# A change to a kernel

A Trainium2 kernel in raw Bass. Each change is traced through the code before it is run; then its result is given, and at the end why.

## The inputs

From the reference program:

~~~python
kernel_name = 'mk_vit_tower_postln_d2_tok_img1024_r4_194d34'
~~~

The reference program's inputs, by name, type and shape:

~~~text
x: float32 [8, 256, 64, 2]
L0_tok_log_dt: float32 [256]
L0_tok_inv_A_real: float32 [256, 64]
L0_tok_A_imag: float32 [256, 64]
L0_tok_B_ri: float32 [256, 64, 2]
L0_attn_Wqkv: float32 [256, 768]
L0_attn_Wout: float32 [256, 256]
L0_attn_head_scales: float32 [8]
L0_attn_head_dirs: float32 [8, 3]
L0_ffn_ln_g: float32 [256]
L0_ffn_ln_b: float32 [256]
L0_ffn_wq: float32 [256, 256]
L0_ffn_wk: float32 [256, 256]
L0_ffn_wv: float32 [256, 256]
L0_ffn_wo: float32 [256, 256]
L0_ffn_gate_w: float32 [8, 256]
L0_ffn_w1: float32 [8, 256, 1024]
L0_ffn_b1: float32 [8, 1024]
L0_ffn_w2: float32 [8, 1024, 256]
L0_ffn_b2: float32 [8, 256]
L1_attn_Wq: float32 [256, 128]
L1_attn_Wk: float32 [256, 128]
L1_attn_Wv: float32 [256, 256]
L1_attn_Wgk1: float32 [256, 16]
L1_attn_Wgk2: float32 [16, 128]
L1_attn_bgk2: float32 [128]
L1_attn_Wg: float32 [256, 256]
L1_attn_Wo: float32 [256, 256]
L1_attn_gw: float32 [64]
L1_ffn_W1: float32 [8, 256, 1024]
L1_ffn_b1: float32 [8, 1024]
L1_ffn_W2: float32 [8, 1024, 256]
L1_ffn_b2: float32 [8, 256]
L1_ffn_Wg: float32 [256, 8]
L1_ffn_bg: float32 [8]
~~~

## The kernel

This version passes the check below. Parts that the changes do not touch are left out, as marked.

~~~python
import numpy as np
from contextlib import ExitStack
import concourse.bass as bass
from concourse import mybir
fp32 = mybir.dt.float32
f32r = mybir.dt.float32r
bf16 = mybir.dt.bfloat16
i32 = mybir.dt.int32
u32 = mybir.dt.uint32
ALU = mybir.AluOpType
ACT = mybir.ActivationFunctionType
AX = mybir.AxisListType
P = 128
B, T, D = 8, 256, 256
N_STATE = 64
DC = D // P
LN_EPS = 1e-5
NEG = -1e30
class Counted:
    def __init__(self, eng, sem):
        self.eng, self.sem, self.n = eng, sem, 0
    def mark(self, ins):
        self.n += 1
        ins.then_inc(self.sem, 1)
        return ins
    def step(self, ins):
        self.mark(ins)
        self.eng.wait_ge(self.sem, self.n)
    def sync(self):
        if self.n:
            self.eng.wait_ge(self.sem, self.n)
class Weights:
    def __init__(self, nc, ctx, whole, io):
        def sb(name, shape):
            return ctx.enter_context(nc.sbuf_tensor(name, shape, fp32))
        def rows_view(ap):
            return ap.rearrange("(c p) n -> p c n", p=P)
        self.loaded = whole.enter_context(nc.semaphore("weights_loaded"))
# ... lines 39 to 71 left out
class Constants:
    PARTS = {"q_hi": (0, 2), "q_lo": (1, 3), "k_hi": (0, 3), "k_lo": (1, 2)}
    N_POOL, N_ONES = 12, 5
    def __init__(self, nc, ctx, whole):
        def sb(name, shape, dt=fp32):
            return ctx.enter_context(nc.sbuf_tensor(name, shape, dt))
        self.in_place, self.ready = whole.enter_context(nc.semaphore("c_in_place")), whole.enter_context(nc.semaphore("c_ready"))
        self.ones_col, self.steps = whole.enter_context(nc.semaphore("c_ones_col")), whole.enter_context(nc.semaphore("c_steps"))
# ... lines 80 to 90 left out
    def by_pool(self, pool, g, ident):
# ... lines 92 to 102 left out
        g.affine_select(out=self.mask_s[:, :], in_=self.mask_s[:, :], compare_op=ALU.is_ge, fill=NEG,
                        base=0, pattern=[[-1, P]], channel_multiplier=1).then_inc(done, 1)
        g.affine_select(out=self.mask_t[:, :], in_=self.mask_t[:, :], compare_op=ALU.is_ge, fill=NEG,
                        base=0, pattern=[[1, P]], channel_multiplier=-1).then_inc(done, 1)
        g.affine_select(out=self.mask_g[:, :], in_=self.mask_g[:, :], compare_op=ALU.is_ge, fill=0.0,
                        base=0, pattern=[[1, P]], channel_multiplier=-1).then_inc(done, 1)
# ... lines 109 to 113 left out
    def by_vector(self, dve, v, ident, wt):
# ... lines 115 to 141 left out
        dve.sem_inc(self.ready, 1)
def s4_tokens(nc, ctx, whole, x, log_dt, inv_a_real, a_imag, b_ri, h0, ident, xs, weights, consts):
    CH, HF, NB, NA = B, T // P, 64, 4
    HP, GT = P, 32
    GROUPS = ((0, 32), (32, 32), (64, 32), (96, 16), (112, 16))
    NG = len(GROUPS)
# ... lines 148 to 152 left out
    def sb(name, shape, dt=fp32):
        return ctx.enter_context(nc.sbuf_tensor(name, shape, dt))
# ... lines 155 to 158 left out
    exi = sb("s4_exi", [P, 2 + HF * N_STATE], i32)
# ... lines 160 to 172 left out
    p8 = sb("s4_p8", [P, 2, HP, N8])
    pt1, pt2 = sb("s4_pt1", [P, 2, GT, CH, NA]), sb("s4_pt2", [P, 2, GT, CH, NA])
    out = [sb(f"s4_out{i}", [P, TI, NB]) for i in range(4)]
    ps = [ctx.enter_context(nc.psum_tensor(f"s4_ps{i}", [P, 512], fp32)) for i in range(5)]
    second = ctx.enter_context(nc.psum_tensor("s4_second", [P, 1024], fp32))
    ps_out = ps[3:5]
    def factor(k):
# ... lines 180 to 186 stand in the diff
    banks_full, copied = sem("s4_banks_full"), sem("s4_copied")
    factors, eighths, heads_in = sem("s4_factors"), sem("s4_eighths"), sem("s4_heads_in")
    discrete, da_turned = sem("s4_discrete"), sem("s4_da_turned")
    stored = [sem(f"s4_stored{i}") for i in range(4)]
    steps, psteps, constants = sem("s4_steps"), sem("s4_psteps"), sem("s4_constants")
    NLOAD = 4
    NT = 2 * CH
    def cmul(v, s, temps, dst, src, d):
        u, w = temps
        s.mark(v.tensor_tensor(u[0], src[0], d[0], ALU.mult))
        s.mark(v.tensor_tensor(w[0], src[1], d[1], ALU.mult))
        s.mark(v.tensor_tensor(u[1], src[0], d[1], ALU.mult))
        s.step(v.tensor_tensor(w[1], src[1], d[0], ALU.mult))
        s.mark(v.tensor_tensor(dst[0], u[0], w[0], ALU.subtract))
        s.step(v.tensor_tensor(dst[1], u[1], w[1], ALU.add))
    def powers_of(v, s, dst, src, d, tokens, n):
        shp = [P, tokens, n]
        dr, di = (d[:, i, :].unsqueeze(2).to_broadcast(shp) for i in range(2))
        u = [t1[:, i, 0:tokens * n].rearrange("p (t n) -> p t n", n=n) for i in range(2)]
        w = second[:, 0:tokens * n].rearrange("p (t n) -> p t n", n=n)
        s.mark(v.tensor_tensor(u[0], src[0], dr, ALU.mult))
        s.mark(v.tensor_tensor(u[1], src[0], di, ALU.mult))
# ... lines 209 to 212 left out
    with nc.Block() as block:
        @block.sync
        def _(sp):
            sp.dma_start(ea[:, 0:HF], log_dt).then_inc(loaded, 16)
            sp.dma_start(ea[:, HF:].rearrange("p (f n) -> p f n", f=HF),
                         inv_a_real.rearrange("(f p) n -> p f n", p=P)).then_inc(loaded, 16)
            sp.dma_start(aim[:, :, :], a_imag.rearrange("(f p) n -> p f n", p=P)).then_inc(loaded, 16)
            sp.dma_start(bin_[:, :, :, :], b_ri.rearrange("(f p) n r -> p f n r", p=P)).then_inc(loaded, 16)
            for f in range(HF):
                sp.dma_start(xin[:, :, f].rearrange("p c n r -> p c (n r)"),
                             x[:, f * P:(f + 1) * P].rearrange("c p n r -> p c (n r)")).then_inc(x_loaded, 16)
            for dst, src in weights.loads:
                sp.dma_start(dst, src).then_inc(weights.loaded, 16)
            for n in range(HF * NG - 1):
                g, f = n // HF, n % HF
                sp.wait_ge(copied, n + 1)
                for j in range(J):
                    ti = GROUPS[g][1] // J
                    t0 = f * P + GROUPS[g][0] + j * ti
                    sp.dma_start(h0[t0:t0 + ti].rearrange("t c (a b) -> (c a) t b", b=NB),
                                 out[n % 4][j * M:(j + 1) * M, 0:ti, :]).then_inc(stored[n % 4], 16)
            for k in range(4):
                sp.wait_ge(stored[k], 16 * J * len(range(k, NG * HF, 4)))
        @block.gpsimd
        def _(pool):
            nc.gpsimd.memset(ident[:, :], 0.0).then_inc(constants, 1)
            pool.wait_ge(constants, 1)
            nc.gpsimd.affine_select(out=ident[:, :], in_=ident[:, :], compare_op=ALU.not_equal, fill=1.0,
                                    base=0, pattern=[[-1, P]], channel_multiplier=1).then_inc(constants, 1)
            g_ = nc.gpsimd
            s = Counted(pool, psteps)
            nc.gpsimd.memset(zero[:, :], 0.0).then_inc(constants, 1)
# ... lines 245 to 251 stand in the diff
                cmul(g_, s, [[t[:, i, :, 0:n] for i in range(2)] for t in (bt1, bt2)],
                     [bs[:, i, :, n:2 * n] for i in range(2)], [bs[:, i, :, 0:n] for i in range(2)],
                     [dk[k][:, i, :].unsqueeze(2).to_broadcast([P, HP, n]) for i in range(2)])
            pool.wait_ge(columns, 4)
            for g in range(NG):
                tok, count = tokens_of(g), GROUPS[g][1]
                shape = [P, count, CH, NA]
# ... lines 259 to 261 left out
                cmul(g_, s, [[t[:, i, 0:count] for i in range(2)] for t in (pt1, pt2)],
                     [cs[g % 2][:, i, 0:count] for i in range(2)],
                     [xT[:, i, :, tok].rearrange("p c t -> p t c").unsqueeze(3).to_broadcast(shape) for i in range(2)],
                     [bs[:, i, tok, :].unsqueeze(2).to_broadcast(shape) for i in range(2)])
                pool.sem_inc(strides, 1)
            consts.by_pool(pool, g_, ident)
            pool.wait_ge(zeroed, 16)
        @block.vector
        def _(dve):
# ... lines 271 to 301 left out
            dve.sem_inc(discrete, 1)
# ... lines 303 to 306 left out
            dve.sem_inc(squares, 1)
            for k in range(7):
# ... lines 309 to 313 left out
                dve.sem_inc(squares, 1)
# ... lines 315 to 320 left out
            dve.sem_inc(eighths, 1)
            dve.wait_ge(factors, 6)
            for g in range(NG):
# ... lines 324 to 326 left out
                for k in range(3, 6):
# ... lines 328 to 330 left out
                    base = [p8[:, i, tok, :] if k == 3 else pg[:, i, :, 0:n] for i in range(2)]
                    powers_of(v, s, [pg[:, i, :, n:2 * n] for i in range(2)], base, factor(k)[:, :, tok], count, n)
                dve.sem_inc(powers, 1)
# ... lines 334 to 336 left out
        def _(act):
# ... lines 338 to 362 left out
            for g in range(NG):
# ... lines 364 to 368 left out
                for f in range(HF):
                    n = HF * g + f
                    if n >= 4:
                        act.wait_ge(stored[n % 4], 16 * J * (n // 4))
# ... lines 373 to 378 left out
            for j in range(J):
                ti = GROUPS[-1][1] // J
                t0 = P + GROUPS[-1][0] + j * ti
                act.dma_start(h0[t0:t0 + ti].rearrange("t c (a b) -> (c a) t b", b=NB),
                              out[n % 4][j * M:(j + 1) * M, 0:ti, :]).then_inc(stored[n % 4], 16)
        @block.tensor
        def _(pe):
# ... lines 386 to 405 left out
            for g in range(NG):
# ... lines 407 to 411 left out
                for i in range(ti):
                    for part in range(2):
                        for j in range(J):
                            t = j * ti + i
                            for f in range(HF):
                                rows = slice(64 * f, 64 * f + 64)
# ... lines 418 to 423 left out
class Signals:
    def __init__(self, nc, ctx, prefix):
        self.nc, self.ctx, self.prefix, self.all = nc, ctx, prefix, {}
    def __call__(self, name):
        if name not in self.all:
            self.all[name] = self.ctx.enter_context(self.nc.semaphore(f"{self.prefix}_{name}"))
# ... lines 430 to 435 left out
def rsqrt_steps(s, v, x, y, a):
    s.step(v.tensor_scalar(y.bitcast(i32), x.bitcast(i32), 1, None, ALU.logical_shift_right))
    s.step(v.tensor_scalar(y.bitcast(i32), y.bitcast(i32), -1.0, float(0x5F3759DF), ALU.mult, ALU.add))
    for _ in range(3):
        s.step(v.scalar_tensor_tensor(a, y, -0.5, y, ALU.mult, ALU.mult))
        s.step(v.tensor_tensor(a, a, x, ALU.mult))
        s.step(v.scalar_tensor_tensor(y, a, 1.5, y, ALU.add, ALU.mult))
PAIRS = B // 2
NTB = 4
# ... lines 445 to 447 left out
E_IT = 2
# ... lines 449 to 455 left out
        self.kind, self.pair, self.local, self.index = kind, pair, local, index
# ... lines 457 to 462 left out
        self.row = 32 * (self.head % 4)
# ... lines 464 to 471 left out
class Plan:
# ... lines 473 to 505 left out
    def __init__(self):
        self.units, self.slots = [], []
        self.base, self.start = {}, {}
        work = {"x": [], "a": [], "b": []}
        for item in self.X_ORDER:
# ... lines 511 to 514 left out
            kind, pair = item
            self.base[kind, pair], self.start[kind, pair] = len(self.units), len(self.slots)
            for local in range(0, 16 if kind == "X0" else 64, 2):
                two = [Unit(kind, pair, local + i, len(self.units) + i, self.base[kind, pair]) for i in range(2)]
# ... lines 519 to 574 left out
        self.order, self.tickets = [], []
# ... lines 576 to 614 left out
    def two(self, slot, lag):
        at = slot - lag
        return self.slots[at] if 0 <= at < len(self.slots) else ()
    def last(self, slot, lag):
        two = self.two(slot, lag)
# ... lines 620 to 652 left out
def main_loop(nc, ctx, whole, io, h0, x3, ident, weights, consts):
    plan = Plan()
    uses = BankUses(plan.tickets)
    def sb(name, shape, dt=fp32, c=ctx):
        return c.enter_context(nc.sbuf_tensor(name, shape, dt))
# ... lines 658 to 666 left out
    stats = {s: sb("stats_" + s, [P, NTB, 6]) for s in "ab"}
    mv = {s: sb("mv_" + s, [P, NTB, 2]) for s in "ab"}
    rs = {s: [sb(f"rs{i}_{s}", [P, 16]) for i in range(3)] for s in "ab"}
# ... lines 670 to 673 left out
    acc = [sb(f"acc{i}", [P, T]) for i in range(2)]
# ... lines 675 to 683 left out
    b2b = sb("b2b", [P, E_IT, D])
# ... lines 685 to 702 left out
    ps = [scores_ps[:, 0, :], scores_ps[:, 1, :], turned_ps[:, 0, :], turned_ps[:, 1, :]] + \
        [ctx.enter_context(nc.psum_tensor(f"ps{i}", [P, 512], fp32)) for i in range(4, 8)]
    sg = Signals(nc, ctx, "m")
# ... lines 706 to 726 left out
    def _(sp):
# ... lines 728 to 747 left out
        def x_stream():
            for s in range(len(plan.slots)):
                if s == plan.start["X0", 1] + 7 + AV_LAG:
                    sp.wait_ge(sg("av_done"), plan.base["X0", 1] + 16)
# ... lines 752 to 770 left out
        def y1a(p):
# ... lines 772 to 777 left out
            if more:
                sp.wait_ge(sg("b2_used"), p + 1)
# ... lines 780 to 787 left out
        def y1b(p):
            yield from pause(22)
            sp.wait_ge(sg("h3"), p + 1)
# ... lines 791 to 798 left out
        sp.dma_start(b1r[:, :], io["L0_ffn_b1"].rearrange("e (c p) -> (e c) p", p=P)).then_inc(sg("b1_in"), 16)
        load_b2(0)
        plan.weave(x_stream(), a_stream(), b_stream())
        sp.wait_ge(sg("x3_out"), 32 * PAIRS)
# ... lines 803 to 824 left out
    def _(pe):
# ... lines 826 to 877 left out
        def add_maxima(v):
            r = slice(v.row, v.row + 32)
            bank, rows, which = ps[2 + v.index % 2], mrow[r, v.group % 2, :], pick[r, v.lane, :]
# ... lines 881 to 901 left out
        def values(u):
            k = u.step
            if k:
                pe.wait_ge(sg("acc"), k)
# ... lines 906 to 910 left out
            for kt in range(2):
                for i in range(u.quad):
                    w = plan.units[u.index - u.quad + 1 + i]
                    rows = ps[4][i * w.vw:(i + 1) * w.vw]
# ... lines 915 to 922 left out
        def outputs_t(u):
            pe.wait_ge(sg("acc"), u.step + 1)
# ... lines 925 to 971 left out
        def features(name, p, w, side, rows=P):
# ... lines 973 to 1154 left out
    def _(act):
        sc = nc.scalar
        def x_stream():
            for s in range(len(plan.slots)):
                u = plan.last(s, MT_LAG)
                if u and u.ends_group:
# ... lines 1161 to 1163 left out
                    sc.copy(mrow[:, u.group % 2, :], ps[5][:, T:]).then_inc(sg("mrow"), 1)
                u = plan.last(s, AV_LAG + 1)
                if u and u.ends_quad:
# ... lines 1167 to 1169 left out
                    sc.copy(acc[u.step % 2][:, :], ps[4][:, 0:T]).then_inc(sg("acc"), 1)
# ... lines 1171 to 1184 left out
        def turned(name, p, side):
            sc.copy(tt[side][:, 0, :], full(name + "_t0", p)[:, :]).then_inc(sg("y_act_" + side), 1)
# ... lines 1187 to 1189 left out
        def y3(p):
            turned("h", p, "a")
            yield
            if p >= 2:
                act.wait_ge(sg("st_full"), plan.base["X0", p - 1 - (p == 2)] + 16)
            for t in range(2):
                sc.copy(qk0[p][:, 0, t, :], full(f"q{t}", p)[:, :]).then_inc(sg("y_act_a"), 1)
                yield from pause(2)
            if p >= 2:
                act.wait_ge(sg("av_done"), plan.base["X0", p - 1 - (p == 2)] + 16)
# ... lines 1200 to 1203 left out
        def y2(p):
            turned("p0", p, "a")
            yield from pause(6)
            sc.activation(tt["a"][:, 0, :], full("xn_t0", p)[:, :], ACT.Identity, bias=wt.lnb[:, 0:1],
                          scale=wt.lng[:, 0:1]).then_inc(sg("y_act_a"), 1)
            yield
            for n in range(4):
                sc.copy(nat[("q_hi", "k_hi")[n % 2]][:, n // 2, :], full(f"n{n}", p)[:, :]).then_inc(sg("y_act_a"), 1)
                yield
            for n in range(2):
                third = (2 * p + n) % 3
                if 2 * p + n >= 3:
                    q, b = divmod(2 * p + n - 3, 2)
                    act.wait_ge(sg("av_done"), plan.base["X1", q] + 32 * (b + 1))
# ... lines 1218 to 1232 left out
        def y1a(p):
# ... lines 1234 to 1237 left out
            for e in range(E_IT):
                for n in range(4):
                    if n % 2:
                        for m in (n - 1, n):
                            bank = full(f"up{e}{m}", p)
                            for i in range(2):
                                f = 2 * m + i
                                sc.activation(hid[:, e, f, :], bank[:, i * T:(i + 1) * T], ACT.Gelu,
                                              bias=b1c[:, (E_IT * p + e) * FT0 + f:(E_IT * p + e) * FT0 + f + 1])\
# ... lines 1247 to 1251 left out
        def y1b(p):
# ... lines 1253 to 1257 left out
            sc.copy(u1[:, :], full("u", p)[0:16, :]).then_inc(sg("y_act_" + side), 1)
            yield from pause(2)
            for tb in range(NTB):
                bank = full(f"vg{tb}", p)
                sc.copy(vg[:, tb, :], bank[:, 0:D]).then_inc(sg("y_act_" + side), 1)
                sc.copy(ob[:, tb, :], bank[:, D:]).then_inc(sg("y_act_" + side), 1)
                if tb == 0:
                    act.wait_ge(sg("g_abs"), p + 1)
                    sc.activation(ge, ge, ACT.Exp).then_inc(sg("g_exp"), 1)
                    act.wait_ge(sg("g_exp"), p + 1)
                    sc.activation(ge, ge, ACT.Ln, bias=1.0).then_inc(sg("g_ln"), 1)
                if tb == 3:
                    act.wait_ge(sg("g_sum"), p + 1)
                    sc.activation(ge, gz, ACT.Exp).then_inc(sg("g_decay"), 1)
                    sc.activation(gm, gz, ACT.Exp, scale=-1.0).then_inc(sg("g_decay"), 1)
                    sc.activation(dr[:, :], dr[:, :], ACT.Exp).then_inc(sg("g_decay"), 1)
                yield
            acted(act, "vg3", p)
            sc.activation(yb[side][:, :, :], ob[:, :, :], ACT.Exp, scale=-1.0).then_inc(sg("g_gate"), 1)
            yield
            act.wait_ge(sg("g_gate"), 3 * p + 1)
            sc.activation(yb[side][:, :, :], yb[side][:, :, :], ACT.Ln, bias=1.0).then_inc(sg("g_gate"), 1)
            yield
            act.wait_ge(sg("g_gate"), 3 * p + 2)
            sc.activation(yb[side][:, :, :], yb[side][:, :, :], ACT.Exp, scale=-1.0).then_inc(sg("g_gate"), 1)
            sc.copy(kT[:, :, :], full("kt", p)[:, 0:2 * P].rearrange("p (b k) -> p b k", b=2)).then_inc(sg("y_act_" + side), 1)
            yield from pause(4)
            for bb in range(2):
                bank = full(f"o{bb}", p)
                sc.activation(tt[side][:, bb, :], bank[:, :], ACT.Square).then_inc(sg("y_act_" + side), 1)
# ... lines 1288 to 1304 left out
        sc.copy(b1c[:, :], ps[0][:, 0:8 * FT0]).then_inc(sg("b1_in_place"), 1)
        plan.weave(x_stream(), a_stream(), b_stream())
    @block.vector
    def _(dve):
        v = nc.vector
        def x_stream():
            s = Counted(dve, sg("x_steps"))
            def maxima(us):
                u, blocks = us[0], 3 if us[0].causal else 2
# ... lines 1314 to 1318 left out
            def split(u):
# ... lines 1320 to 1325 left out
                for b in range(2):
                    rows = mx_hl[:, i, b, :].rearrange("p (g r) -> p r g", g=4)
# ... lines 1328 to 1330 left out
                for b in range(2):
                    rows = mx_hl[:, i, b, :].rearrange("p (g r) -> p r g", g=4)
# ... lines 1333 to 1335 left out
            def normalise(u):
# ... lines 1337 to 1343 left out
                v.tensor_tensor(heads_out[u.kind][:, 2 * u.bb:2 * u.bb + 2, h * u.dim:(h + q) * u.dim]
                                .rearrange("p b (h d) -> p b h d", h=q), o[:, :, :, 0:u.dim],
                                rc[:, 0:2 * q].rearrange("p (b h) -> p b h", b=2).unsqueeze(3)
                                .to_broadcast([P, 2, q, u.dim]), ALU.mult).then_inc(sg("norm"), 1)
# ... lines 1348 to 1371 left out
        def moments(side):
# ... lines 1373 to 1376 left out
            x_, y_, a_ = (r[:, 0:NTB] for r in rs[side])
# ... lines 1378 to 1389 left out
        def signal(name):
            s.sync()
            dve.sem_inc(sg(name), 1)
        def y3(p):
            turned("h", p, "a")
            yield
            if p >= 2:
                dve.wait_ge(sg("st_full"), plan.base["X0", p - 1 - (p == 2)] + 16)
# ... lines 1398 to 1402 left out
        def y2(p):
# ... lines 1404 to 1427 left out
            for n in range(4):
                w, bank = "qk"[n % 2], full(f"n{n}", p)
                acted(dve, f"n{n}", p)
                v.tensor_tensor(nat[w + "_lo"][:, n // 2, :], bank[:, :], nat[w + "_hi"][:, n // 2, :].bitcast(fp32),
                                ALU.subtract).then_inc(sg("y_dve_a"), 1)
# ... lines 1433 to 1446 left out
        def y1a(p):
# ... lines 1448 to 1450 left out
            for n in range(2):
                add_projection("p1", p, n, h, False, "b")
                if n:
                    dve.sem_inc(sg("xf"), 1)
# ... lines 1455 to 1458 left out
            for e in range(E_IT):
                for n in range(4):
                    if n == 0:
# ... lines 1462 to 1464 left out
                        if e:
                            dve.sem_inc(sg("b2_used"), 1)
# ... lines 1467 to 1479 left out
        def y1b(p):
# ... lines 1481 to 1540 left out
            x_, y_, a_ = (r[:, :] for r in rs[side])
# ... lines 1542 to 1559 left out
            normalised(side, h, rs[side][1])
# ... lines 1561 to 1569 left out
        plan.weave(x_stream(), a_stream(), b_stream())
    block_ctx.close()
def expert_mixture(nc, ctx, io, x3, xs, ys, out, ident):
    NTB = B * T // P
    E, F = 8, 1024
    FT = F // P
    GRP, NG = 4, NTB // 4
# ... lines 1577 to 1594 stand in the diff
    b1r, b1c = sb("x_b1r", [E * FT, P]), sb("x_b1c", [P, E * FT])
    b2b = sb("x_b2b", [P, E, D])
    rank = sb("x_rank", [P, E])
    before, ones = sb("x_before", [P, P]), sb("x_ones", [P, P])
    lo, pr, eq, oh1, oh2, both, sa, sc_ = (sb(f"x_{n}", [P, NTB, E])
                                          for n in ("lo", "pr", "eq", "oh1", "oh2", "both", "sa", "sc"))
# ... lines 1601 to 1608 stand in the diff
    ps = [ctx.enter_context(nc.psum_tensor(f"x_ps{i}", [P, 512], fp32)) for i in range(8)]
    with nc.Block() as block:
# ... lines 1611 to 1617 stand in the diff
            sp.dma_start(b1r[:, :], io["L1_ffn_b1"].rearrange("e (c p) -> (e c) p", p=P)).then_inc(sg("small"), 16)
            for e in range(E):
                sp.dma_start(w1[:, e], io["L1_ffn_W1"][e].rearrange("(c p) n -> p c n", p=P)).then_inc(sg("w_in"), 16)
                sp.dma_start(w2[:, e], io["L1_ffn_W2"][e].rearrange("(c p) n -> p c n", p=P)).then_inc(sg("w_in"), 16)
            sp.dma_start(b2b[:, :, :], io["L1_ffn_b2"].partition_broadcast(P)).then_inc(sg("w_in"), 16)
            sp.wait_ge(sg("scattered"), 16 * 2 * NTB)
# ... lines 1624 to 1641 stand in the diff
            g = nc.gpsimd
            g.iota(rank[:, :], pattern=[[1, E]], base=-E, channel_multiplier=0,
                   allow_small_or_imprecise_dtypes=True).then_inc(sg("constants"), 1)
# ... lines 1645 to 1669 stand in the diff
            def group_t(g):
                pe.wait_ge(sg(f"x_in{g}"), 16)
                if g >= 2:
                    for c in range(DC):
                        pe.wait_ge(sg(f"xT{c}"), g - 1)
                for c in range(DC):
                    for k in range(GRP):
                        last = tr(ps[g % 2 * 2 + c][:, k * P:(k + 1) * P], acc[:, g * GRP + k, c * P:(c + 1) * P],
                                  ident[:, :])
                    last.then_inc(sg("xT_full"), 1)
            def scores(g):
                for c in range(DC):
                    pe.wait_ge(sg(f"xT{c}"), g + 1)
                for k in range(GRP):
                    tb = g * GRP + k
                    for c in range(DC):
                        last = mm(ps[4][:, tb * E:(tb + 1) * E], xTr[:, g % 2, c, k * P:(k + 1) * P], wg[:, c, :],
# ... lines 1687 to 1690 left out
            tr(ps[6][:, 0:E * FT], b1r[:, :], ident[0:E * FT, 0:E * FT]).then_inc(sg("b1_full"), 1)
# ... lines 1692 to 1699 left out
            mm(ps[5][:, NTB * E:2 * NTB * E], ones[:, :], flat, start=True, stop=True).then_inc(sg("counts_full"), 1)
            def rows_t(i):
                pe.wait_ge(sg(f"xt_in{i % XR}"), 16 * (i // XR + 1))
                if i >= 2:
                    pe.wait_ge(sg("xtT"), i - 1)
# ... lines 1705 to 1709 left out
            pe.wait_ge(sg("te"), 1)
            pe.wait_ge(sg("w_in"), 16 * (2 * E + 1))
            expert = None
            for i in range(TILES + 1):
                last_expert = expert
                if i < TILES:
                    expert = pe.value_load(te[0:1, i:i + 1], min_val=0, max_val=E - 1)
                    pe.wait_ge(sg("xtT"), i + 1)
# ... lines 1718 to 1738 left out
        def _(act):
            sc = nc.scalar
            for g in range(NG):
# ... lines 1742 to 1744 left out
                sc.copy(xTr[:, g % 2, 0, :], ps[g % 2 * 2][:, :]).then_inc(sg("xT0"), 1)
            act.wait_ge(sg("b1_full"), 1)
            sc.copy(b1c[:, :], ps[6][:, 0:E * FT]).then_inc(sg("b1"), 1)
            act.wait_ge(sg("shifted"), 1)
            sc.activation(pr[:, :, :], lo[:, :, :], ACT.Exp).then_inc(sg("exps"), 1)
            act.wait_ge(sg("two"), 1)
            sc.activation(dd[:, :], m2[:, :], ACT.Exp).then_inc(sg("exps"), 1)
            def rows_in(i):
# ... lines 1753 to 1755 left out
                sc.copy(xtT[:, i % 2, :, :], ps[6 + i % 2][:, 0:D].rearrange("p (c t) -> p c t", c=DC))\
                    .then_inc(sg("xtT"), 1)
            rows_in(0)
            act.wait_ge(sg("te"), 1)
            act.wait_ge(sg("b1"), 1)
            for i in range(TILES):
                if i + 1 < TILES:
                    rows_in(i + 1)
                expert = act.value_load(te[0:1, i:i + 1], min_val=0, max_val=E - 1)
                if i >= 2:
                    act.wait_ge(sg("down_full"), i - 1)
                for f in range(FT):
                    if f % KH == 0:
# ... lines 1769 to 1774 stand in the diff
            s = Counted(dve, sg("dve_steps"))
            shape = [P, NTB, E]
            def over(ap):
                return ap.unsqueeze(2).to_broadcast(shape)
            for g in range(NG):
                if g >= 2:
                    dve.wait_ge(sg("scores_full"), g - 1)
# ... lines 1782 to 1785 left out
            dve.wait_ge(sg("scores_full"), NG)
            s.step(v.tensor_tensor(lo[:, :, :], ps[4][:, 0:NTB * E].rearrange("p (t e) -> p t e", e=E),
                                   bg[:, :].unsqueeze(1).to_broadcast(shape), ALU.add))
            s.step(v.tensor_reduce(m1[:, :], lo[:, :, :], AX.X, ALU.max))
            v.tensor_tensor(lo[:, :, :], lo[:, :, :], over(m1[:, :]), ALU.subtract).then_inc(sg("shifted"), 1)
            dve.wait_ge(sg("exps"), 1)
            s.step(v.tensor_reduce(m1[:, :], pr[:, :, :], AX.X, ALU.add))
            s.step(v.reciprocal(m1[:, :], m1[:, :]))
            s.step(v.tensor_tensor(pr[:, :, :], pr[:, :, :], over(m1[:, :]), ALU.mult))
            for m, oh in ((m1, oh1), (m2, oh2)):
                s.step(v.tensor_reduce(m[:, :], pr[:, :, :], AX.X, ALU.max))
                s.step(v.tensor_tensor(eq[:, :, :], pr[:, :, :], over(m[:, :]), ALU.is_equal))
# ... lines 1798 to 1803 stand in the diff
                                              oh[:, :, :].rearrange("p t e -> p (t e)"), -4.0,
                                              pr[:, :, :].rearrange("p t e -> p (t e)"), ALU.mult, ALU.add))
            v.tensor_tensor(both[:, :, :], oh1[:, :, :], oh2[:, :, :], ALU.add).then_inc(sg("both"), 1)
            v.tensor_tensor(m2[:, :], m2[:, :], m1[:, :], ALU.subtract).then_inc(sg("two"), 1)
            dve.wait_ge(sg("exps"), 2)
# ... lines 1809 to 1814 stand in the diff
            s.step(v.tensor_copy(sa[:, :, :], total))
            src, dst = sa, sc_
            for d in (1, 2, 4, 8):
                s.mark(v.tensor_copy(dst[:, 0:d, :], src[:, 0:d, :]))
                s.step(v.tensor_tensor(dst[:, d:, :], src[:, d:, :], src[:, 0:NTB - d, :], ALU.add))
                src, dst = dst, src
            s.step(v.tensor_scalar(cnti[:, :], src[:, NTB - 1, :], float(P - 1), None, ALU.add))
# ... lines 1822 to 1825 left out
            for d in (1, 2, 4):
                s.mark(v.tensor_copy(b[:, 0:d], a[:, 0:d]))
                s.step(v.tensor_tensor(b[:, d:], a[:, d:], a[:, 0:E - d], ALU.add))
                a, b = b, a
            s.step(v.tensor_tensor(cnt[:, :], a[:, :], cnt[:, :], ALU.subtract))
            s.step(v.tensor_scalar(cnt[:, :], cnt[:, :], float(P), None, ALU.mult))
            s.step(v.tensor_tensor(src[:, :, :], src[:, :, :], total, ALU.subtract))
            s.step(v.tensor_tensor(src[:, :, :], src[:, :, :], inside, ALU.add))
            s.step(v.tensor_tensor(src[:, :, :], src[:, :, :], cnt[:, :].unsqueeze(1).to_broadcast(shape), ALU.add))
            for k, oh in enumerate((oh1, oh2)):
# ... lines 1836 to 1846 stand in the diff
                expert = dve.value_load(te[0:1, i:i + 1], min_val=0, max_val=E - 1)
                if i >= 2:
# ... lines 1849 to 1897 stand in the diff
            weights = Weights(nc, layers, whole, io)
            consts = Constants(nc, layers, whole)
            with ExitStack() as ctx:
                s4_tokens(nc, ctx, whole, io["x"], io["L0_tok_log_dt"], io["L0_tok_inv_A_real"],
                          io["L0_tok_A_imag"], io["L0_tok_B_ri"], h0, ident, xs, weights, consts)
            with ExitStack() as ctx:
                main_loop(nc, ctx, whole, io, h0, x3, ident, weights, consts)
        with ExitStack() as ctx:
            expert_mixture(nc, ctx, io, x3, xs, ys, out, ident)
_UNUSED = ("L0_ffn_gate_w",)
def kernel(**inputs):
# ... lines 1909 to 1912 left out
    for name, value in inputs.items():
# ... lines 1914 to 1916 left out
        if name == "L0_tok_log_dt":
            a = np.ascontiguousarray(a.reshape(T // P, P).T)
# ... lines 1919 to 1923 left out
~~~

## The check

Each version is built for the chip and then run in the instruction-level simulator with its race detector on. The run must end, and the outputs must be finite and agree with the reference within bounds. A version can fail by a data race, a semaphore race, a deadlock, NaN or inf, wrong values, a read of memory that it has not written, or a refusal by the build. The simulator fills memory that was never written with NaN and refuses most reads of bytes that still belong to an earlier tile.

## Change 1, to the kernel above

~~~diff
--- before.py
+++ after.py
@@ -180,7 +180,7 @@
         return ps[k // 2][:, k % 2 * 2 * HP:(k % 2 + 1) * 2 * HP].rearrange("p (i t) -> p i t", i=2)
     def sem(n):
         return whole.enter_context(nc.semaphore(n))
-    zero = sb("s4_zero", [P, D])
+    zero = sb("s4_zero", [P, xs.shape[1]])
     loaded, x_loaded, zeroed = (sem(f"s4_{n}") for n in ("loaded", "x_loaded", "zeroed"))
     b_turned, b_heads, transposed, columns = (sem(f"s4_{n}") for n in ("b_turned", "b_heads", "transposed", "columns"))
     squares, powers, strides, negated = (sem(f"s4_{n}") for n in ("squares", "powers", "strides", "negated"))
@@ -245,7 +245,7 @@
             pool.wait_ge(constants, 3)
             rows = xs.shape[0] // P
             pool.dma_start(xs.rearrange("(p r) d -> p r d", p=P),
-                           zero[:, :].unsqueeze(1).to_broadcast([P, rows, D])).then_inc(zeroed, 16)
+                           zero[:, :].unsqueeze(1).to_broadcast([P, rows, xs.shape[1]])).then_inc(zeroed, 16)
             pool.wait_ge(squares, 8)
             pool.wait_ge(b_heads, 2)
             for k, n in ((6, 1), (7, 2)):
@@ -1577,18 +1577,19 @@
     TILES = xs.shape[0] // P
     KH = FT // 2
     XR = 4
-    GR = 8
+    DX = xs.shape[1]
+    ROW, FIRST, SHARE, MORE = range(D, DX)
     def sb(name, shape, dt=fp32):
         return ctx.enter_context(nc.sbuf_tensor(name, shape, dt))
     sg = Signals(nc, ctx, "x")
-    acc = sb("x_acc", [P, NTB, D])
+    acc = sb("x_acc", [P, NTB, DX])
     with ExitStack() as early:
         xTr = early.enter_context(nc.sbuf_tensor("x_Tr", [P, 2, DC, GRP * P], fp32))
     with ExitStack() as late:
-        pair = late.enter_context(nc.sbuf_tensor("x_pair", [P, GR, 2, D], fp32))
+        pair = late.enter_context(nc.sbuf_tensor("x_pair", [P, NTB, 2, D], fp32))
     w1s = sb("x_w1s", [P, 2, DC, F])
     w1, w2 = sb("x_w1", [P, E, DC, F]), sb("x_w2", [P, E, FT, D])
-    xt, xtT = sb("x_xt", [P, XR, D]), sb("x_xtT", [P, 2, DC, P])
+    xt, xtT = sb("x_xt", [P, XR, DX]), sb("x_xtT", [P, 2, DC, P])
     hT = sb("x_hT", [P, 2, FT, P])
     y = sb("x_y", [P, 2, D])
     wg, bg = sb("x_wg", [P, DC, E]), sb("x_bg", [P, E])
@@ -1601,8 +1602,10 @@
     m1, m2, ix, dd = (sb(f"x_{n}", [P, NTB]) for n in ("m1", "m2", "ix", "dd"))
     cnt, cum, cum2 = (sb(f"x_{n}", [P, E]) for n in ("cnt", "cum", "cum2"))
     cnti = sb("x_cnti", [P, E], i32)
-    tile_no, past = sb("x_tile_no", [1, TILES, E]), sb("x_past", [1, TILES, E])
-    tef, te = sb("x_tef", [1, TILES]), sb("x_te", [1, TILES], i32)
+    tile_no, past = sb("x_tile_no", [P, TILES, E]), sb("x_past", [P, TILES, E])
+    tef, te = sb("x_tef", [P, TILES]), sb("x_te", [1, TILES], i32)
+    other, share, own, rowf = (sb(f"x_{n}", [P, 1]) for n in ("other", "share", "own", "rowf"))
+    row, shift = sb("x_row", [P, 2], u32), sb("x_shift", [P, GRP])
     slotf, slot = sb("x_slotf", [P, 2, NTB]), sb("x_slot", [P, 2, NTB], u32)
     stats, mv = sb("x_stats", [P, NTB, 6]), sb("x_mv", [P, NTB, 2])
     rs = [sb(f"x_rs{i}", [P, GRP]) for i in range(3)]
@@ -1611,7 +1614,7 @@
         @block.sync
         def _(sp):
             for g in range(NG):
-                sp.dma_start(acc[:, g * GRP:(g + 1) * GRP, :],
+                sp.dma_start(acc[:, g * GRP:(g + 1) * GRP, 0:D],
                              x3[2 * g:2 * g + 2].rearrange("b (k p) d -> p (b k) d", p=P)).then_inc(sg(f"x_in{g}"), 16)
             sp.dma_start(wg[:, :, :], io["L1_ffn_Wg"].rearrange("(c p) e -> p c e", p=P)).then_inc(sg("small"), 16)
             sp.dma_start(bg[:, :], io["L1_ffn_bg"].partition_broadcast(P)).then_inc(sg("small"), 16)
@@ -1624,18 +1627,22 @@
             def load_tile(i):
                 if i >= XR:
                     sp.wait_ge(sg("xt_full"), i - XR + 1)
+                    sp.wait_ge(sg("y"), i - XR + 1)
                 sp.dma_start(xt[:, i % XR, :], xs[i * P:(i + 1) * P, :]).then_inc(sg(f"xt_in{i % XR}"), 16)
             for i in range(XR - 1):
                 load_tile(i)
-            for i in range(TILES):
-                if i + XR - 1 < TILES:
-                    load_tile(i + XR - 1)
-                sp.wait_ge(sg("y"), i + 1)
-                sp.dma_start(ys[i * P:(i + 1) * P, :], y[:, i % 2, :]).then_inc(sg(f"y_out{i % 2}"), 16)
+            for i in range(XR - 1, TILES):
+                load_tile(i)
+            sp.wait_ge(sg("y_out0"), 16 * ((TILES + 1) // 2))
+            sp.wait_ge(sg("y_out1"), 16 * (TILES // 2))
+            for g in range(NG):
+                rows = ys[2 + 2 * g * GRP * P:2 + 2 * (g + 1) * GRP * P]
+                sp.dma_start(pair[:, g * GRP:(g + 1) * GRP], rows.rearrange("(b p k) d -> p b k d", p=P, k=2))\
+                    .then_inc(sg(f"pair_in{g}"), 16)
             for g in range(NG):
                 sp.wait_ge(sg("normed"), GRP * (g + 1))
                 sp.dma_start(out[2 * g:2 * g + 2].rearrange("b (k p) d -> p (b k) d", p=P),
-                             acc[:, g * GRP:(g + 1) * GRP, :]).then_inc(sg("stored"), 16)
+                             pair[:, g * GRP:(g + 1) * GRP, 1, :]).then_inc(sg("stored"), 16)
             sp.wait_ge(sg("stored"), 16 * NG)
         @block.gpsimd
         def _(pool):
@@ -1645,25 +1652,23 @@
             g.iota(tile_no[:, :, :], pattern=[[1, TILES], [0, E]], base=0, channel_multiplier=0,
                    allow_small_or_imprecise_dtypes=True).then_inc(sg("constants"), 1)
             g.memset(ones[:, :], 1.0).then_inc(sg("constants"), 1)
+            g.iota(acc[:, :, ROW], pattern=[[2 * P, NTB]], base=2, channel_multiplier=2,
+                   allow_small_or_imprecise_dtypes=True).then_inc(sg("row_numbers"), 1)
             pool.wait_ge(sg("constants"), 3)
             g.affine_select(out=before[:, :], in_=ones[:, :], compare_op=ALU.is_ge, fill=0.0, base=-1,
                             pattern=[[1, P]], channel_multiplier=-1).then_inc(sg("constants"), 1)
             pool.wait_ge(sg("slots"), 1)
             for g_ in range(NG):
                 pool.wait_ge(sg(f"x_in{g_}"), 16)
+            pool.wait_ge(sg("row_numbers"), 1)
             for tb in range(NTB):
                 for k in range(2):
                     g.indirect_dma_start(out=xs[:, :], out_offset=bass.IndirectOffsetOnAxis(slot[:, k, tb:tb + 1], 0),
                                          in_=acc[:, tb, :], in_offset=None).then_inc(sg("scattered"), 16)
-            pool.wait_ge(sg("y_out0"), 16 * ((TILES + 1) // 2))
-            pool.wait_ge(sg("y_out1"), 16 * (TILES // 2))
-            for tb in range(NTB):
-                if tb >= GR:
-                    pool.wait_ge(sg("combined"), tb - GR + 1)
-                for k in range(2):
-                    g.indirect_dma_start(out=pair[:, tb % GR, k, :], out_offset=None, in_=ys[:, :],
-                                         in_offset=bass.IndirectOffsetOnAxis(slot[:, k, tb:tb + 1], 0))\
-                        .then_inc(sg(f"pair_in{tb % GR}"), 16)
+            for i in range(TILES):
+                pool.wait_ge(sg("y"), i + 1)
+                g.indirect_dma_start(out=ys[:, :], out_offset=bass.IndirectOffsetOnAxis(row[:, i % 2:i % 2 + 1], 0),
+                                     in_=y[:, i % 2, :], in_offset=None).then_inc(sg(f"y_out{i % 2}"), 16)
         @block.tensor
         def _(pe):
             mm, tr = nc.tensor.matmul, nc.tensor.transpose
@@ -1769,6 +1774,10 @@
                         act.wait_ge(sg("up_full"), 2 * i + f // KH + 1)
                     sc.activation(hT[:, i % 2, f, :], ps[2 * (i % 2) + f // KH][:, f % KH * P:(f % KH + 1) * P], ACT.Relu,
                                   bias=b1c[:, bass.ds(expert * FT + f, 1)]).then_inc(sg("hT"), 1)
+            for tb in range(NTB):
+                act.wait_ge(sg("roots"), tb // GRP + 1)
+                sc.activation(pair[:, tb, 1, :], pair[:, tb, 0, :], ACT.Identity, bias=shift[:, tb % GRP:tb % GRP + 1],
+                              scale=rs[1][:, tb % GRP:tb % GRP + 1]).then_inc(sg("normed"), 1)
         @block.vector
         def _(dve):
             v = nc.vector
@@ -1798,6 +1807,8 @@
                 s.step(v.tensor_tensor(eq[:, :, :], eq[:, :, :], rank[:, :].unsqueeze(1).to_broadcast(shape),
                                        ALU.mult))
                 s.step(v.tensor_reduce(ix[:, :], eq[:, :, :], AX.X, ALU.min))
+                if m is m1:
+                    s.mark(v.tensor_scalar(acc[:, :, FIRST], ix[:, :], float(E), None, ALU.add))
                 s.step(v.tensor_tensor(oh[:, :, :], rank[:, :].unsqueeze(1).to_broadcast(shape), over(ix[:, :]),
                                        ALU.is_equal))
                 s.step(v.scalar_tensor_tensor(pr[:, :, :].rearrange("p t e -> p (t e)"),
@@ -1809,6 +1820,8 @@
             s.step(v.tensor_scalar(m1[:, :], dd[:, :], 1.0, None, ALU.add))
             s.step(v.reciprocal(m1[:, :], m1[:, :]))
             s.mark(v.tensor_tensor(dd[:, :], dd[:, :], m1[:, :], ALU.mult))
+            s.step(v.tensor_copy(acc[:, :, SHARE], m1[:, :]))
+            s.mark(v.tensor_tensor(acc[:, :, MORE], dd[:, :], m1[:, :], ALU.subtract))
             dve.wait_ge(sg("counts_full"), 1)
             inside = ps[5][:, 0:NTB * E].rearrange("p (t e) -> p t e", e=E)
             total = ps[5][:, NTB * E:2 * NTB * E].rearrange("p (t e) -> p t e", e=E)
@@ -1836,11 +1849,11 @@
                 s.step(v.tensor_tensor(oh[:, :, :], oh[:, :, :], src[:, :, :], ALU.mult))
                 s.step(v.tensor_reduce(slotf[:, k, :], oh[:, :, :], AX.X, ALU.add))
             v.tensor_copy(slot[:, :, :], slotf[:, :, :]).then_inc(sg("slots"), 1)
-            s.step(v.tensor_tensor(past[:, :, :], a[0:1, :].unsqueeze(1).to_broadcast([1, TILES, E]),
+            s.step(v.tensor_tensor(past[:, :, :], a[:, :].unsqueeze(1).to_broadcast([P, TILES, E]),
                                    tile_no[:, :, :], ALU.is_le))
             s.step(v.tensor_reduce(tef[:, :], past[:, :, :], AX.X, ALU.add))
             s.step(v.tensor_scalar(tef[:, :], tef[:, :], float(E - 1), None, ALU.min))
-            v.tensor_copy(te[:, :], tef[:, :]).then_inc(sg("te"), 1)
+            v.tensor_copy(te[:, :], tef[0:1, :]).then_inc(sg("te"), 1)
             dve.wait_ge(sg("te"), 1)
             dve.wait_ge(sg("w_in"), 16 * (2 * E + 1))
             def take_w1(i):
@@ -1849,49 +1862,57 @@
                     dve.wait_ge(sg("up_full"), 2 * (i - 1))
                 v.tensor_copy(w1s[:, i % 2], w1[:, bass.ds(expert, 1)].rearrange("p o c f -> p (o c) f"))\
                     .then_inc(sg("w1_now"), 1)
+            def destination(i):
+                mine = xt[:, i % XR]
+                dve.wait_ge(sg(f"xt_in{i % XR}"), 16 * (i // XR + 1))
+                s.step(v.tensor_scalar(other[:, :], mine[:, FIRST:FIRST + 1], tef[:, i:i + 1], None, ALU.not_equal))
+                s.mark(v.tensor_tensor(rowf[:, :], other[:, :], mine[:, ROW:ROW + 1], ALU.add))
+                s.mark(v.scalar_tensor_tensor(share[:, :], other[:, :], mine[:, MORE:MORE + 1],
+                                              mine[:, SHARE:SHARE + 1], ALU.mult, ALU.add))
+                s.step(v.tensor_scalar(own[:, :], other[:, :], -1.0, 1.0, ALU.mult, ALU.add))
+                if i >= 2:
+                    dve.wait_ge(sg(f"y_out{i % 2}"), 16 * (i // 2))
+                s.mark(v.tensor_copy(row[:, i % 2:i % 2 + 1], rowf[:, :]))
             take_w1(0)
             take_w1(1)
             for j in range(TILES):
                 if j + 2 < TILES:
                     take_w1(j + 2)
+                destination(j)
                 expert = dve.value_load(te[0:1, j:j + 1], min_val=0, max_val=E - 1)
                 dve.wait_ge(sg("down_full"), j + 1)
-                if j >= 2:
-                    dve.wait_ge(sg(f"y_out{j % 2}"), 16 * (j // 2))
-                v.tensor_tensor(y[:, j % 2, :], ps[4 + j % 2][:, 0:D], b2b[:, bass.ds(expert, 1), :]
-                                .rearrange("p o d -> p (o d)"), ALU.add).then_inc(sg("y"), 1)
-            for tb in range(1, NTB, 2):
-                two = (tb - 1, tb)
-                for k, share in ((0, m1), (1, dd)):
-                    for t in two:
-                        if k == 0:
-                            dve.wait_ge(sg(f"pair_in{t % GR}"), 32 * (t // GR + 1))
-                        s.mark(v.scalar_tensor_tensor(acc[:, t, :], pair[:, t % GR, k, :], share[:, t:t + 1],
-                                                      acc[:, t, :], ALU.mult, ALU.add))
-                    s.sync()
-                dve.sem_inc(sg("combined"), 2)
-                for t in two:
-                    s.mark(v.bn_stats(stats[:, t, :], acc[:, t, :]))
-                if tb % GRP == GRP - 1:
-                    g = slice(tb - GRP + 1, tb + 1)
-                    s.sync()
-                    for k in range(g.start, g.stop):
-                        s.mark(v.bn_aggr(mv[:, k, :], stats[:, k, :]))
-                    s.sync()
-                    x_, y_, a_ = (r[:, :] for r in rs)
-                    s.step(v.tensor_scalar(x_, mv[:, g, 1], LN_EPS, None, ALU.add))
-                    rsqrt_steps(s, v, x_, y_, a_)
-                    for k in range(g.start, g.stop):
-                        v.tensor_scalar(acc[:, k, :], acc[:, k, :], mv[:, k, 0:1], rs[1][:, k % GRP:k % GRP + 1],
-                                        ALU.subtract, ALU.mult).then_inc(sg("normed"), 1)
-                    dve.wait_ge(sg("normed"), g.stop)
+                s.step(v.tensor_tensor(y[:, j % 2, :], ps[4 + j % 2][:, 0:D], b2b[:, bass.ds(expert, 1), :]
+                                       .rearrange("p o d -> p (o d)"), ALU.add))
+                s.step(v.tensor_scalar(y[:, j % 2, :], y[:, j % 2, :], share[:, :], None, ALU.mult))
+                s.step(v.scalar_tensor_tensor(y[:, j % 2, :], xt[:, j % XR, 0:D], own[:, :], y[:, j % 2, :],
+                                              ALU.mult, ALU.add))
+                dve.sem_inc(sg("y"), 1)
+            for g in range(NG):
+                blocks = range(g * GRP, (g + 1) * GRP)
+                dve.wait_ge(sg(f"pair_in{g}"), 16)
+                for tb in blocks:
+                    s.mark(v.tensor_tensor(pair[:, tb, 0, :], pair[:, tb, 0, :], pair[:, tb, 1, :], ALU.add))
+                s.sync()
+                for tb in blocks:
+                    s.mark(v.bn_stats(stats[:, tb, :], pair[:, tb, 0, :]))
+                s.sync()
+                for tb in blocks:
+                    s.mark(v.bn_aggr(mv[:, tb, :], stats[:, tb, :]))
+                s.sync()
+                x_, y_, a_ = (r[:, :] for r in rs)
+                if g:
+                    dve.wait_ge(sg("normed"), GRP * g)
+                s.step(v.tensor_scalar(x_, mv[:, g * GRP:(g + 1) * GRP, 1], LN_EPS, None, ALU.add))
+                rsqrt_steps(s, v, x_, y_, a_)
+                s.step(v.scalar_tensor_tensor(shift[:, :], mv[:, g * GRP:(g + 1) * GRP, 0], -1.0, y_, ALU.mult, ALU.mult))
+                dve.sem_inc(sg("roots"), 1)
 def two_layers(nc, io, out):
     h0 = nc.dram_tensor("h0", (T, B, D), fp32).ap()
     x3 = nc.dram_tensor("x3", (B, T, D), fp32).ap()
     TOP, E = 2, 8
     slots = ((TOP * B * T + E * (P - 1)) // P) * P
-    xs = nc.dram_tensor("x_slots", (slots, D), fp32).ap()
-    ys = nc.dram_tensor("y_slots", (slots, D), fp32).ap()
+    xs = nc.dram_tensor("x_slots", (slots, D + 4), fp32).ap()
+    ys = nc.dram_tensor("y_rows", (2 + TOP * B * T, D), fp32).ap()
     with ExitStack() as whole:
         ident = whole.enter_context(nc.sbuf_tensor("ident", [P, P], fp32))
         with ExitStack() as layers:
~~~

### Trace

1. The diff in order.
 - `zero` and the clearing DMA of `xs` widen from 256 to `xs.shape[1]` = 260.
 - `acc` and `xt` become 260 wide, with ROW, FIRST, SHARE, MORE = 256..259. `pair` grows from 8 to 16 blocks.
 - `tile_no`, `past` and `tef` take 128 partitions. `other`, `share`, `own`, `rowf`, `row` and `shift` are new.
 - SP: `x_in` writes columns 0:D. `load_tile` adds a wait on `y`. The store of `ys` goes, `pair_in{g}` loads arrive, and the output comes from `pair[..., 1, :]`.
 - Pool: an iota fills ROW (`row_numbers`). The gathers become scatters of `y` to `ys` through `row`.
 - ACT: 16 normalising activations run behind `roots`.
 - DVE: FIRST, SHARE, MORE, `destination` and a new final loop. `combined` goes.
 - DRAM: `xs` is 260 wide and `ys` has 4098 rows.

2. Shapes. Slots are (4096 + 1016)//128*128 = 4992, so TILES = 39. The clear writes [128, 39, 260] from a fully memset `zero`. The scatter sends `acc[:, tb, :]`, 260 wide, into rows 260 wide. These agree.

3. Who writes the four extra columns? The iota gives ROW = 2 + 2p + 256tb, so token tb*128+p has 2 + 2*token; the last token, 2047, has 4096. Pool waits for `row_numbers`. For FIRST, `ix` holds index-8 and adding 8.0 gives the expert; it is marked, and steps follow before `ix` is rewritten. SHARE is a step after the mark on `dd`, so `dd` has landed when MORE = `dd` - `m1` is issued. Later steps cover MORE before `slots`. All four are in place before the scatter.

4. Do the iota and the `x_in` DMAs collide, being unordered? One writes column 256 of each block and the others columns 0..255. In bytes, 1024..1027 of each 1040-byte row against 0..1023: disjoint.

5. `tef` on all partitions: `past` compares `a[:, :]` with `tile_no`, whose channel multiplier is 0. `a` has P partitions, from the all-ones matmul counts. `te` still comes from `tef[0:1, :]`.

6. Trips of `destination`. At j = 0 `xt_in0` >= 16, then `other` = (FIRST != tef). `rowf` = ROW + other; `share` = other*MORE + SHARE, which is m1 or dd; `own` = 1 - other. The `own` step waits for the two marks before it. At j = 2 `y_out0` >= 16 holds back both `row[:, 0:1]` and `y[:, 0, :]` until scatter 0 has landed. At j = 38 it is `y_out0` >= 304, that is 19 scatters (0, 2, .., 36). The increments of scatter 38 need `y` >= 39, so they cannot meet this wait early.

7. Is `row` complete when Pool reads it? Its copy is only marked, but three steps follow before `dve.sem_inc(sg("y"), 1)`, and each waits for the full count. The in-place writes to `y` are steps too. `share` and `own` are rewritten only after the previous tile's steps.

8. Can a load replace `xt` while DVE reads columns 0:D? Load 4 waits for `xt_full` >= 1 and `y` >= 1; load 38 waits for 35 of each, so tile 34 is finished. DVE at tile 4 needs load 4, which needs tile 0 only. There is no cycle, and Pool needs `y` alone for its scatters.

9. Values. A token's first row is share*y + x and its second is share*y. Their sum is the old `acc` plus both shares. Rows 2..4097 are each written by one live slot. The load of group g takes 2+1024g up to 2+1024(g+1), viewed `(b p k)`: row 2 + 2*token + k. Group 3 ends at 4098, the tensor's size.

10. SP waits for `y_out0` >= 320 and `y_out1` >= 304: 20 and 19 scatters. So no `ys` load starts early.

11. Overlay of `pair`. Both nested stacks close at once, so `w1s` (16384 bytes) starts where `pair` starts. The old `pair` also had 16384 bytes; now 32768 covers `w1s` and the first 16384 of `w1`, experts 0 and 1. Every `take_w1` precedes the last `y` on DVE, PE's use of `w1s` precedes `down_full` >= 39, and the `pair` load follows all `y_out`. The reuse is ordered. `w1s` and `w1` together hold 81920 bytes, so the overlay adds nothing to the peak. The printed tensors come to about 199.5 KB against about 208 KiB, with several KiB spare. The 16 bytes in `s4_zero` are small growth.

12. Final loop. DVE adds into `pair[:, tb, 0, :]`, syncs, takes statistics, and syncs twice more. At g = 1 it waits for `normed` >= 4 before rewriting `rs` and `shift`; at g = 3 it waits for 12. ACT waits for `roots` >= 1 for tb 0..3 and >= 4 for tb 12..15. `shift` = -mean*root, so ACT gives x*root - mean*root. SP waits for `normed` >= 16 before the last store. ACT writes half 1 after DVE's sum has read it. The bias and scale are [128,1] operands, which the Trainium skill's ScalarE page allows.

13. Padding slots hold zeros. ROW = 0, FIRST = 0 and share = 0 give row 0 in tiles of expert 0 and row 1 elsewhere. Are these writes ordered? Scatter 38 waits for `y` >= 39, and tile 38's DVE work waited for scatter 36 only. Scatter 37, on `y_out1`, may be in flight. Where both tiles hold padding, both write `ys` row 1. The Trainium skill's DMA page says two DMAs on one queue are not ordered and that a repeated row keeps one writer's data.

14. Does that reach a result? Rows 0 and 1 are never read, since the loads start at row 2, so values and NaN are untouched. What stands open is whether the detector charges two indirect writes on one Pool queue at row level. The passing version had 32 unordered scatters into `xs[:, :]`, so writes to one tensor are not refused wholesale; but those rows were distinct, and this does not settle repeated ones.

15. Weighing. Counts, shapes, overlay and arithmetic hold. The riskiest new access is the scatter into `ys`: `y_out{j%2}` closes its source and offsets, and the start at row 2 closes its results. The unordered writes to discard rows 0 and 1 are the only exposure, as a data race. The forecast is a narrow pass, with a race report next.

Verdict before the run: it passes the check (chance of passing: 60 in 100).

### Result

The version failed with a data race.

~~~text
RaceCondition: Single-core race (core 0)
WRITE(y_rows) without proper synchronization with prior op WRITE(y_rows) that updates x_y_out1 to 288, but this WRITE only waited on x_y_out1 >= 272. Both are SDMA packets (numbered per (queue, engine) ring, over the whole run, in the order their producers registered them): prior is packets on SWDGE queue 0 (qPoolDynamic) engines 0,1,2,3,4,5,6,7,8,9,10,11,12,13,14,15 (#68 on engine 0); current is packets on SWDGE queue 0 (qPoolDynamic) engines 0,1,2,3,4,5,6,7,8,9,10,11,12,13,14,15 (#69 on engine 0): the two DMAs spray these bytes over their engines differently (or the simulator does not know w [cut]
Prior Instruction I-11439 :  PL DMACopy out=[dt.float32@y_rows_set:[[256, 4098], [1, 256]]] in=[dt.float32@x_y_set+256:[[512, 128], [1, 256]], dt.uint32@x_row_set+1:[[2, 128], [1, 1]], R[Pool_last_index_11437]] queue=qPoolDynamic mode=Copy oob_is_err=True cce_op=AluOpType.bypass single_packet=False ant_dge_precooked=False  update:S[x_y_out1]+=16
Current Instruction I-11443 :  PL DMACopy out=[dt.float32@y_rows_set:[[256, 4098], [1, 256]]] in=[dt.float32@x_y_set:[[512, 128], [1, 256]], dt.uint32@x_row_set:[[2, 128], [1, 1]], R[Pool_last_index_11441]] queue=qPoolDynamic mode=Copy oob_is_err=True cce_op=AluOpType.bypass single_packet=False ant_dge_precooked=False  update:S[x_y_out0]+=16
~~~

## Trying a fix

Step 13 found it one tile later. The prior write is scatter 35, which takes `x_y_out1` to 288; the current one is scatter 36, whose inherited wait is DVE's 272 at j = 35. Pool must complete each scatter before issuing the next. The message is cut.

~~~diff
--- before.py
+++ after.py
@@ -1668,4 +1668,6 @@
             for i in range(TILES):
                 pool.wait_ge(sg("y"), i + 1)
+                if i:
+                    pool.wait_ge(sg(f"y_out{(i - 1) % 2}"), 16 * ((i - 1) // 2 + 1))
                 g.indirect_dma_start(out=ys[:, :], out_offset=bass.IndirectOffsetOnAxis(row[:, i % 2:i % 2 + 1], 0),
                                      in_=y[:, i % 2, :], in_offset=None).then_inc(sg(f"y_out{i % 2}"), 16)
~~~

Scatter 36 now waits for `y_out1` >= 288, so every write to rows 0 and 1 follows the previous scatter's completion. Each wait counts only scatters already issued on Pool, so no cycle forms, and the next increment on that semaphore is issued after the wait. No space is added. Repeated discard rows inside one scatter remain, and the final loads and normalisation may hide a second fault; both seem less likely than a pass. Chance of passing: 85 in 100.

The patched version passed the check.

The run confirms that ordering neighbouring scatters clears the check; the patched version was not run on a chip. The patch cures the race, but it also orders neighbouring scatters that share no row. Repeated discard rows inside one scatter stay unordered, and the check did not report them: 896 padding slots over 39 tiles and two rows make some certain.

"One tile later" is wrong: step 13's pair, 37 and 38, is two later. "Pool must complete each scatter" is too strong: distinct rows would also do.

## Why change 1 failed

The deciding rule is the message's, and the Trainium skill's DMA page agrees: one queue does not order two DMAs' writes to the same bytes. Even within one ring, a write after an earlier write is not ordered. Before the change, SP stored each tile to `ys[i * P:(i + 1) * P]`, so padding kept rows of its own.

On a chip the results would not suffer (not run): share and x are 0 there, so zeros are written, and the loads start at row 2. Only the checker objects.

The trace in hindsight. Step 13 had the cause: "Where both tiles hold padding, both write `ys` row 1."

Step 14 is where the forecast slipped. Its statement about values holds, but it left open whether the detector charges the repeated rows, though the check lists a data race as a failure of its own, beside wrong values, and makes no exception for bytes that nobody reads. It also named the 32 scatters into `xs[:, :]`, and said rightly that their distinct rows do not settle repeated ones.

Step 15 then weighed this as the only exposure and still forecast a pass. The printed numbers gave it more weight: 4992 slots against 4096 live ones leave 896 padding slots for two rows, and `y_out{j%2}` leaves the neighbouring scatter open. The patched version closes that gap with one wait per scatter after the first. Step 11's total of 199.5 KB is not itemised, but both versions were built and run, so the space sufficed.

To carry over. When DMAs that may be in flight together can write the same bytes, as scatters with a shared discard row do, check that they are ordered or hit distinct rows, on one queue too; the race check counts one DMA's write against another's even where nobody reads the row.
